# A change to a kernel

A Trainium2 kernel in raw Bass. Each change is traced through the code before it is run; then its result is given, and at the end why.

## The inputs

The reference program's inputs, by name, type and shape:

~~~text
x: float32 [32, 32, 128]
itok_B_0_63: int32 [32]
itok_B_0_2: int32 [32]
itok_B_0_7: int32 [32]
L0_cond_W: float32 [64, 128, 128]
L0_cond_b: float32 [64, 128]
L1_cond_W1: float32 [128, 32]
L1_cond_b1: float32 [32]
L1_cond_v: float32 [32]
L2_cond_weight: float32 [8, 128, 128]
L2_cond_bias: float32 [8, 128]
L3_cond_wi: float32 [512, 128]
L3_cond_wo: float32 [128, 512]
L3_cond_common_wi_a: float32 [16, 128]
L3_cond_common_wi_b: float32 [512, 16]
L3_cond_common_wo_a: float32 [16, 512]
L3_cond_common_wo_b: float32 [128, 16]
L3_cond_experts_wi_a: float32 [8, 16, 128]
L3_cond_experts_wi_b: float32 [8, 512, 16]
L3_cond_experts_wo_a: float32 [8, 16, 512]
L3_cond_experts_wo_b: float32 [8, 128, 16]
~~~

## The kernel

This version passes the check below. Parts that the changes do not touch are left out, as marked.

~~~python
from contextlib import ExitStack
import concourse.bass as bass
from concourse import mybir
# ... lines 4 to 9 stand in the diff
P = 128
ALPHA = 2.0
NEG_INF = -1e30
def build_program(nc, x, cat_ids, type_ids, expert_ids, W0, b0, W1, b1, v, W2, b2, wi, wo,
                  cwi_a, cwi_b, cwo_a, cwo_b, ewi_a, ewi_b, ewo_a, ewo_b, out):
    B, S, D = x.shape
    NCAT = W0.shape[0]
    A = W1.shape[1]
    E = W2.shape[0]
    F = wi.shape[0]
    R = cwi_a.shape[0]
    Q = P // S
    NT = B // Q
    NG = NT // 2
    GB = 2 * Q
    HT = NT // 2
    HB = B // 2
    HN = HT * P
    NC = F // P
# ... lines 29 to 42 stand in the diff
        RING = [bank[5], bank[6], bank[7]]
        ident = sb("ident", [P, P])
        quad = sb("quad", [P, Q, S])
        dist_all = sb("dist_all", [P, Q, S])
        dist_own = sb("dist_own", [P, Q, S])
        dist = sb("dist", [P, S])
        prow = sb("prow", [P, 1])
        krow = sb("krow", [KB, 1])
        oh_ids = sb("oh_ids", [KB, B], I32)
        oh_idf = sb("oh_idf", [KB, B])
        onehot = sb("onehot", [KB, NT, Q, S])
        ty_ids = sb("ty_ids", [P, B], I32)
        ty_f = sb("ty_f", [P, NT, Q])
# ... lines 56 to 68 stand in the diff
        ex_ids = sb("ex_ids", [P, B], I32)
        ex_f = sb("ex_f", [P, B])
        ex_off = sb("ex_off", [P, B])
# ... lines 72 to 77 stand in the diff
        b1_sb = sb("b1_sb", [P, 1])
        v_sb = sb("v_sb", [P, 1])
        v_blocks = sb("v_blocks", [P, Q, S])
        w2_nat = sb("w2_nat", [P, E, D])
        w2_t = sb("w2_t", [P, E, D])
        w2_sel = sb("w2_sel", [P, B, D])
        wi_nat = sb("wi_nat", [P, NC, D])
        wo_nat = sb("wo_nat", [P, P, NC])
        cwi_a_sb = sb("cwi_a_sb", [R, D])
        cwi_b_nat = sb("cwi_b_nat", [P, NC, R])
        cwo_a_sb = sb("cwo_a_sb", [R, P, NC])
        cwo_b_nat = sb("cwo_b_nat", [P, R])
# ... lines 90 to 94 left out
        cb_t = sb("cb_t", [R, NC + 1, P])
# ... lines 96 to 98 left out
        x0 = sb("x0", [P, NT, D])
        x0b = sb("x0b", [P, NT, D])
        b2tok = sb("b2tok", [P, NT, D])
        x0_t = sb("x0_t", [P, NT, P])
        x1 = sb("x1", [P, NT, D + 2])
        x1_t = sb("x1_t", [P, NT, P])
        attn = sb("attn", [P, NT, S])
        scores = sb("scores", [P, NT, S])
# ... lines 107 to 115 left out
        x2_t = sb("x2_t", [P, NT, P])
# ... lines 117 to 123 left out
        hid_lo = [sb(f"hid_lo{c}", [P, HN], F32R) for c in range(NC)]
        mlp_t = [sb(f"mlp_t{h}", [P, HN]) for h in range(2)]
# ... lines 126 to 132 stand in the diff
            "wi_in", "wo_in", "cwi_in", "cwo_in", "ewi_a_in", "ewi_b_in", "ewo_a_in", "ewo_b_in"))
        out_done = sem("out_done")
        ident_zeroed, ident_ready, quad_step, quad_ready, rows_ready, ones_ready, x2b_ready = (
            sem(n) for n in ("ident_zeroed", "ident_ready", "quad_step", "quad_ready", "rows_ready",
                             "ones_ready", "x2b_ready"))
        bias_zeroed, warm_done = sem("bias_zeroed"), sem("warm_done")
        ewi_b_ready = sem("ewi_b_ready")
        x0_turned, x1_turned, x2_turned, x3_turned = (sem(f"x{k}_turned") for k in range(4))
        w2_turned, cb_turned, prep_turned, bias_spread = (sem(n) for n in (
            "w2_turned", "cb_turned", "prep_turned", "bias_spread"))
        l0_done, attn_in, scores_done, pooled, l2_done = (sem(n) for n in (
            "l0_done", "attn_in", "scores_done", "pooled", "l2_done"))
        low_done, hid_done, low2_done, mlp_done, mlp_turned = (sem(n) for n in (
# ... lines 146 to 153 stand in the diff
            sem(n) for n in ("idf_ready", "onehot_ready", "ex_step", "ex_ready", "dist_step",
# ... lines 155 to 162 stand in the diff
        low_m, low_lo_ready, hid_lo_ready, low2_m, low2_lo_ready, out_ready = (sem(n) for n in (
            "low_m", "low_lo_ready", "hid_lo_ready", "low2_m", "low2_lo_ready", "out_ready"))
        def tiles(g):
            return slice(2 * g, 2 * g + 2)
        def group_bank(b, w=P):
            return b[:, 0:2 * w].rearrange("p (t n) -> p t n", t=2)
        x_tok = x.rearrange("b s d -> (b s) d").rearrange("(t p) d -> p t d", p=P)
        out_tok = out.rearrange("b s d -> (b s) d").rearrange("(t p) d -> p t d", p=P)
        cat_row = cat_ids.rearrange("(o b) -> o b", o=1)
        type_row = type_ids.rearrange("(o b) -> o b", o=1)
        expert_row = expert_ids.rearrange("(o b) -> o b", o=1)
        def gather_w0(eng, regs, ids, b_first, n, landed):
            eng.load(regs[:n], ids[0:1, b_first:b_first + n])
            for k in range(n):
                cat = eng.snap(regs[k], min_val=0, max_val=NCAT - 1)
                b = b_first + k
                eng.dma_start(w0_sb[:, b, :], W0[bass.ds(cat, 1), :, :].rearrange("o d h -> (o d) h"))\
                   .then_inc(landed[b // GB], 16)
        block = ctx.enter_context(nc.Block())
        @block.sync
        def _(sp):
            regs = [sp.alloc_register(f"sp_cat{k}") for k in range(GB)]
            sp.dma_start(oh_ids[0:NCAT, :], cat_row.partition_broadcast(NCAT)).then_inc(oh_in, 16)
# ... lines 186 to 196 stand in the diff
                    sp.wait_ge(out_ready, g + 1)
                    sp.dma_start(out_tok[:, tiles(g), :], out_sb[:, tiles(g), :]).then_inc(out_done, 16)
            sp.wait_ge(out_done, 16 * NG)
        @block.gpsimd
        def _(pool):
            regs = [pool.alloc_register(f"pool_cat{k}") for k in range(PG)]
            pool.memset(ident[:, :], 0.0).then_inc(ident_zeroed, 1)
            pool.wait_ge(ident_zeroed, 1)
            pool.affine_select(out=ident[:, :], in_=ident[:, :], compare_op=ALU.not_equal, fill=1.0, base=0,
                               pattern=[[-1, P]], channel_multiplier=1).then_inc(ident_ready, 1)
            pool.iota(krow[0:NCAT, :], [[0, 1]], 0, channel_multiplier=1,
                      allow_small_or_imprecise_dtypes=True).then_inc(rows_ready, 1)
            pool.wait_ge(rows_ready, 1)
# ... lines 210 to 216 stand in the diff
            pool.iota(dist_all[:, :, :], [[S, Q], [1, S]], 0, channel_multiplier=-1,
                      allow_small_or_imprecise_dtypes=True).then_inc(rows_ready, 1)
            pool.memset(quad[:, :, :], 1.0).then_inc(quad_step, 1)
            pool.wait_ge(quad_step, 1)
            pool.affine_select(out=quad[:, :, :], in_=quad[:, :, :], compare_op=ALU.is_ge, fill=0.0, base=0,
                               pattern=[[-S, Q], [0, S]], channel_multiplier=1).then_inc(quad_step, 1)
# ... lines 223 to 239 stand in the diff
            for g in range(NG):
                pool.wait_ge(b2tok_ready, g + 1)
                pool.wait_ge(x2_ready, 2 * (g + 1))
                pool.tensor_tensor(x2b[:, tiles(g), :], x2[:, tiles(g), :], b2tok[:, tiles(g), :],
                                   ALU.add).then_inc(x2b_ready, 1)
        @block.tensor
        def _(pe):
            def turn_x(src, g, b, done):
# ... lines 248 to 258 stand in the diff
                    mm = pe.matmul(b[:, k * 2 * D:(k + 1) * 2 * D],
                                   onehot[:, 2 * g + k, :, :].rearrange("k q s -> k (q s)"),
                                   bias_rows[:, :], start=True, stop=True)
                mm.then_inc(bias_spread, 1)
            def turn_w2(n, b):
                for k in range(4):
                    mm = pe.transpose(b[:, k * P:k * P + P], w2_nat[:, 4 * n + k, :], ident[:, :])
                mm.then_inc(w2_turned, 1)
            def rows_times(src_t, w, g, done):
                for k in range(2):
                    for q in range(Q):
                        t = 2 * g + k
                        mm = pe.matmul(MIX[g][q * S:q * S + S, k * D:k * D + D], src_t[:, t, q * S:q * S + S],
# ... lines 272 to 283 stand in the diff
                turn_x(x1, g, TURN[g], x1_turned)
            def attn_product(g):
                pe.wait_ge(x1_t_ready, g + 1)
                for q in range(Q):
                    mm = pe.matmul(MIX[g][q * S:q * S + S, 0:2 * S].rearrange("p (t l) -> p t l", t=2),
                                   w1_sb[:, :], x1_t[:, tiles(g), q * S:q * S + S], start=True, stop=True)
                mm.then_inc(attn_in, 1)
            def score_product(g):
                pe.wait_ge(attn_ready, g + 1)
                for q in range(Q):
                    mm = pe.matmul(MIX[g][q * S:q * S + S, 0:2 * S].rearrange("p (t l) -> p t l", t=2),
                                   v_blocks[:, q, :], attn[:, tiles(g), :], start=True, stop=True)
                mm.then_inc(scores_done, 1)
            def pool_rows(g):
                pe.wait_ge(probs_ready, g + 1)
                pe.wait_ge(ones_ready, 1)
                for k in range(2):
                    mm = pe.matmul(MIX[g][:, 256 * k:256 * k + D + 1],
                                   probs_b[:, 2 * g + k, :, :].rearrange("p q j -> p (q j)"),
                                   x1[:, 2 * g + k, 0:D + 1], start=True, stop=True)
                mm.then_inc(pooled, 1)
            def turn_x2(g):
                pe.wait_ge(x2_ready, 2 * (g + 1))
# ... lines 307 to 314 stand in the diff
                turn_x(x3, g, TURN[g], x3_turned)
            def three(acc, w, col, hi, lo, first, last):
                w_hi, w_lo = split[w]
                c = slice(col * P, col * P + P)
                pe.matmul(acc, w_hi[:, c], hi, start=first, stop=False, skip_group_check=True)
# ... lines 320 to 336 left out
            def hidden_dense(h, c):
                wait_ring(h, c + 1)
                three(ring(h, c + 1), "wi", c, half(x3_hi, h), half(x3_lo, h), True, False)
            def hidden_low(h, c):
                if c == 0:
                    pe.wait_ge(low_hi_ready, h + 1)
                    pe.wait_ge(low_lo_ready, h + 1)
                three(ring(h, c + 1), "ewi_b", c, low_hi[0][h][:, :], low_lo[0][h][:, :], False, True)\
                    .then_inc(hid_done, 1)
            def out_low(h, c):
# ... lines 347 to 350 left out
                mm = three(LOW2[:, :], "ewo_a", c, hid_hi[c][:, :], hid_lo[c][:, :], c == 0, c == NC - 1)
                if c == NC - 1:
                    mm.then_inc(low2_done, 1)
            def out_dense(h, c):
                if c == 0 and h == 1:
                    pe.wait_ge(mlp_copied, 2)
                mm = three(OUT[:, :], "wo", c, hid_hi[c][:, :], hid_lo[c][:, :], c == 0, False)
                mm.then_inc(hid_used, 1)
# ... lines 359 to 363 left out
            def turn_mlp(h):
                pe.wait_ge(x3_lo_ready, NG)
                for g in (2 * h, 2 * h + 1):
                    pe.wait_ge(mlp_copied, g + 1)
                    if h == 1:
                        pe.wait_ge(out_ready, g - 1)
                    for k in range(2):
# ... lines 371 to 468 stand in the diff
            pool_rows(2)
            out_low(0, 3)
            out_dense(0, 1)
            pe.wait_ge(x2_ready, 6)
            pool_rows(3)
# ... lines 474 to 494 left out
            for c in range(1, NC):
                out_low(1, c)
            for c in range(1, NC):
                out_dense(1, c)
            out_expert(1)
# ... lines 500 to 515 stand in the diff
                   .then_inc(b2tok_ready, 1)
            def attn_tanh(g):
                act.wait_ge(attn_in, g + 1)
                act.activation(attn[:, tiles(g), :].rearrange("p t l -> p (t l)"), MIX[g][:, 0:2 * S], ACT.Tanh,
                               bias=b1_sb[:, :]).then_inc(attn_ready, 1)
            def exp_scores(g):
                act.wait_ge(below_t_ready, g + 1)
                act.activation(probs_t[:, tiles(g), :].rearrange("p t l -> p (t l)"),
                               below_t[:, tiles(g), :].rearrange("p t l -> p (t l)"), ACT.Exp).then_inc(exp_ready, 1)
            def x3_high(g):
                act.wait_ge(x3_turned, g + 1)
                act.copy(x3_hi[:, 2 * P * g:2 * P * (g + 1)], TURN[g][:, 0:2 * P]).then_inc(x3_hi_ready, 1)
# ... lines 528 to 538 left out
            def copy_mlp(h):
                act.wait_ge(mlp_done, h + 1)
                for k in range(2):
                    c = slice(2 * P * k, 2 * P * (k + 1))
                    act.copy(mlp_t[h][:, c], OUT[:, c]).then_inc(mlp_copied, 1)
# ... lines 544 to 546 left out
            act.dma_start(bias_rows[0:NCAT, 0:D], b0).then_inc(bias_in, 16)
            act.dma_start(oh_ids[NCAT:KB, :], expert_row.partition_broadcast(E)).then_inc(oh_in, 16)
            act.dma_start(bias_rows[NCAT:KB, D:2 * D], b2).then_inc(bias_in, 16)
            act.dma_start(ty_ids[:, :], type_row.partition_broadcast(P)).then_inc(ty_in, 16)
# ... lines 551 to 594 stand in the diff
            exp_scores(3)
            copy_turned(x2_t, TURN[2], 2, 0, x2_turned, x2_t_ready)
            low_high(1, 0, low2_m, low2_hi_ready)
            copy_turned(x2_t, TURN[3], 3, 0, x2_turned, x2_t_ready)
# ... lines 599 to 603 left out
                hidden_high(1, c)
            low_high(1, 1, low2_m, low2_hi_ready)
# ... lines 606 to 617 stand in the diff
                dve.wait_ge(x_in[g // 2], 16)
                dve.wait_ge(bias_spread, g + 1)
                dve.tensor_tensor(x0b[:, tiles(g), :], b[:, :].rearrange("p (t n) -> p t n", t=2)[:, :, 0:D],
                                  x0[:, tiles(g), :], ALU.add).then_inc(x0b_ready, 1)
            def make_x1(g):
                dve.wait_ge(l0_done, g + 1)
                dve.wait_ge(x0b_ready, g + 1)
                dve.tensor_tensor(x1[:, tiles(g), 0:D], group_bank(MIX[g]), x0b[:, tiles(g), :], ALU.add)\
                   .then_inc(x1_ready, 1)
# ... lines 627 to 633 stand in the diff
                dve.tensor_tensor(below[:, t, :], scores[:, t, :], top[:, t].unsqueeze(2).to_broadcast([P, 2, S]),
                                  ALU.subtract).then_inc(below_ready, 1)
                dve.wait_ge(below_ready, g + 1)
                dve.transpose(below_t[:, t, :].rearrange("p t l -> p (t l)"),
                              below[:, t, :].rearrange("p t l -> p (t l)")).then_inc(below_t_ready, 1)
            def block_probs(g):
                dve.wait_ge(exp_ready, g + 1)
                for k in range(2):
                    ins = dve.tensor_tensor(probs_b[:, 2 * g + k, :, :],
                                            probs_t[:, 2 * g + k, :].unsqueeze(1).to_broadcast([P, Q, S]),
                                            quad[:, :, :], ALU.mult)
                ins.then_inc(probs_ready, 1)
            def make_x2(g):
# ... lines 647 to 657 left out
            def make_x3(g):
                dve.wait_ge(l2_done, g + 1)
                dve.wait_ge(x2b_ready, g + 1)
                dve.tensor_tensor(x3[:, tiles(g), :], group_bank(MIX[g]), x2b[:, tiles(g), :], ALU.add)\
                   .then_inc(x3_ready, 1)
            def x3_low(g):
                c = slice(2 * P * g, 2 * P * (g + 1))
                dve.wait_ge(x3_hi_ready, g + 1)
                dve.tensor_tensor(x3_lo[:, c], TURN[g][:, 0:2 * P], x3_hi[:, c].bitcast(F32), ALU.subtract)\
                   .then_inc(x3_lo_ready, 1)
            def prep_low(n, w, b, width):
                dve.wait_ge(prep_hi, n + 1)
                dve.tensor_tensor(split[w][1][:, :], b[:, 0:width], split[w][0][:, :].bitcast(F32), ALU.subtract)\
                   .then_inc(prep_lo, 1)
# ... lines 672 to 681 left out
            def hidden_lo(h, c):
                dve.wait_ge(hid_hi_ready, 4 * h + c + 1)
                dve.scalar_tensor_tensor(out=hid_lo[c][:, :], in0=RING[(5 * h + c + 1) % 3][:, :], scalar=0.0,
                                         in1=hid_hi[c][:, :].bitcast(F32), op0=ALU.max, op1=ALU.subtract)\
                   .then_inc(hid_lo_ready, 1)
            def finish(h):
                for g in (2 * h, 2 * h + 1):
# ... lines 689 to 694 stand in the diff
            dve.tensor_copy(oh_idf[:, :], oh_ids[:, :]).then_inc(idf_ready, 1)
            dve.wait_ge(idf_ready, 1)
            dve.wait_ge(rows_ready, 2)
            for h in range(2):
# ... lines 699 to 709 stand in the diff
            dve.wait_ge(ty_in, 16)
            dve.tensor_copy(ty_f[:, :, :].rearrange("p t q -> p (t q)"), ty_ids[:, :]).then_inc(ty_step, 1)
# ... lines 712 to 744 stand in the diff
            dve.scalar_tensor_tensor(out=cnt_a[:, :], in0=is_ty[:, 1, :], scalar=seen[:, 1:2], in1=cnt_b[:, :],
                                     op0=ALU.mult, op1=ALU.add).then_inc(cnt_step, 1)
            dve.wait_ge(cnt_step, 4)
# ... lines 748 to 811 stand in the diff
            mask_low(0, 1, RING[2], low_done, low_m)
# ... lines 813 to 839 left out
~~~

## The check

Each version is built for the chip and then run in the instruction-level simulator with its race detector on. The run must end, and the outputs must be finite and agree with the reference within bounds. A version can fail by a data race, a semaphore race, a deadlock, NaN or inf, wrong values, a read of memory that it has not written, or a refusal by the build. The simulator fills memory that was never written with NaN and refuses most reads of bytes that still belong to an earlier tile.

## Change 1, to the kernel above

~~~diff
--- before.py
+++ after.py
@@ -4,6 +4,7 @@
 F32 = mybir.dt.float32
 F32R = mybir.dt.float32r
 I32 = mybir.dt.int32
+BF16 = mybir.dt.bfloat16
 ALU = mybir.AluOpType
 ACT = mybir.ActivationFunctionType
 AX_X = mybir.AxisListType.X
@@ -29,14 +30,14 @@
     assert D == P and S == 32 and A == 32 and E * R == P and HN == 512 and NT == 8 and NC == 4
     KB = NCAT + E
     DYN = 4
-    PG = 2
+    PG = 4
     with ExitStack() as ctx:
         def sb(name, shape, dt=F32):
             return ctx.enter_context(nc.sbuf_tensor(name, shape, dt))
         def sem(name):
             return ctx.enter_context(nc.semaphore(name))
         bank = [ctx.enter_context(nc.psum_tensor(f"bank{i}", [P, 512], F32)) for i in range(8)]
-        BIAS = [bank[0], bank[1], bank[3], bank[4]]
+        BIAS = [bank[3], bank[4], bank[5], bank[5]]
         TURN = [bank[0], bank[1], bank[0], bank[1]]
         MIX = [bank[2], bank[3], bank[2], bank[2]]
         LOW2, OUT = bank[3], bank[4]
@@ -56,13 +57,12 @@
         ty_own = sb("ty_own", [P, NT, Q])
         ty = sb("ty", [P, NT])
         is_ty = sb("is_ty", [P, 3, NT])
-        hide = sb("hide", [P, 3, S])
+        hide_sign = sb("hide_sign", [P, NT])
+        own = sb("own", [P, S])
         seen = sb("seen", [P, 2])
-        hide_a = sb("hide_a", [P, NT, S])
-        hide_b = sb("hide_b", [P, NT, S])
-        hide_c = sb("hide_c", [P, NT, S])
-        hide_ab = sb("hide_ab", [P, NT, S])
-        mask = sb("mask", [P, NT, S])
+        hide_side = sb("hide_side", [P, NT, S])
+        hide_own = sb("hide_own", [P, NT, S])
+        hidden = sb("hidden", [P, NT, S])
         cnt_a = sb("cnt_a", [P, NT])
         cnt_b = sb("cnt_b", [P, NT])
         cnt = sb("cnt", [P, NT])
@@ -72,6 +72,7 @@
         ex_le = sb("ex_le", [P, B])
         ex_mask = sb("ex_mask", [P, B])
         warm = sb("warm", [1, 1])
+        busy = sb("busy", [P, 512], BF16)
         bias_rows = sb("bias_rows", [KB, 2 * D])
         w0_sb = sb("w0_sb", [P, B, D])
         w1_sb = sb("w1_sb", [P, A])
@@ -126,7 +127,7 @@
         out_sb = sb("out_sb", [P, NT, D])
         x_in = [sem(f"x_in{h}") for h in range(2)]
         w0_in = [sem(f"w0_in{g}") for g in range(NG)]
-        w0_in_pool = [sem(f"w0_in_pool{g}") for g in range(NG)]
+        w0_in_pool = [sem("w0_in_pool")]
         oh_in, ty_in, ex_in, w1_in, b1_in, v_in, w2_in, bias_in = (sem(n) for n in (
             "oh_in", "ty_in", "ex_in", "w1_in", "b1_in", "v_in", "w2_in", "bias_in"))
         wi_in, wo_in, cwi_in, cwo_in, ewi_a_in, ewi_b_in, ewo_a_in, ewo_b_in = (sem(n) for n in (
@@ -146,8 +147,8 @@
             "low_done", "hid_done", "low2_done", "mlp_done", "mlp_turned"))
         x0_t_ready, x1_t_ready, x2_t_ready, x3_hi_ready = (sem(n) for n in (
             "x0_t_ready", "x1_t_ready", "x2_t_ready", "x3_hi_ready"))
-        w2_t_act, w2_sel_act, prep_hi, b2tok_ready, attn_ready, exp_ready = (sem(n) for n in (
-            "w2_t_act", "w2_sel_act", "prep_hi", "b2tok_ready", "attn_ready", "exp_ready"))
+        w2_t_ready, w2_sel_act, prep_hi, b2tok_ready, attn_ready, exp_ready = (sem(n) for n in (
+            "w2_t_ready", "w2_sel_act", "prep_hi", "b2tok_ready", "attn_ready", "exp_ready"))
         low_hi_ready, hid_hi_ready, low2_hi_ready, mlp_copied = (sem(n) for n in (
             "low_hi_ready", "hid_hi_ready", "low2_hi_ready", "mlp_copied"))
         idf_ready, onehot_ready, ex_step, ex_ready, dist_step, dist_ready, ty_step, mask_step = (
@@ -155,8 +156,8 @@
                              "dist_ready", "ty_step", "mask_step"))
         mask_ready, cnt_step, cnt_ready, v_ready, cb_ready, prep_lo, x0b_ready = (sem(n) for n in (
             "mask_ready", "cnt_step", "cnt_ready", "v_ready", "cb_ready", "prep_lo", "x0b_ready"))
-        w2_t_dve, w2_sel_dve, x1_ready, masked, top_ready, below_ready, below_t_ready = (sem(n) for n in (
-            "w2_t_dve", "w2_sel_dve", "x1_ready", "masked", "top_ready", "below_ready", "below_t_ready"))
+        busy_ready, w2_sel_dve, x1_ready, masked, top_ready, below_ready, below_t_ready = (sem(n) for n in (
+            "busy_ready", "w2_sel_dve", "x1_ready", "masked", "top_ready", "below_ready", "below_t_ready"))
         probs_ready, den_ready, rden_ready, x2_ready, x3_ready, x3_lo_ready = (sem(n) for n in (
             "probs_ready", "den_ready", "rden_ready", "x2_ready", "x3_ready", "x3_lo_ready"))
         hid_used = sem("hid_used")
@@ -186,11 +187,12 @@
             sp.dma_start(x0[:, 0:HT, :], x_tok[:, 0:HT, :]).then_inc(x_in[0], 16)
             gather_w0(sp, regs, cat_row, 0, GB - PG, w0_in)
             sp.wait_ge(oh_in, 32)
-            gather_w0(sp, regs, oh_ids, GB, GB - PG, w0_in)
+            gather_w0(sp, regs, oh_ids, GB, GB, w0_in)
+            sp.dma_start(x0[:, HT:NT, :], x_tok[:, HT:NT, :]).then_inc(x_in[1], 16)
             sp.dma_start(wi_nat[:, :, :], wi.rearrange("(p c) d -> p c d", c=NC)).then_inc(wi_in, 16)
+            gather_w0(sp, regs, oh_ids, 2 * GB, GB, w0_in)
             sp.dma_start(wo_nat[:, :, :], wo.rearrange("d (p c) -> d p c", c=NC)).then_inc(wo_in, 16)
-            for g in range(2, NG):
-                gather_w0(sp, regs, oh_ids, GB * g, GB, w0_in)
+            gather_w0(sp, regs, oh_ids, 3 * GB, GB, w0_in)
             for h in range(2):
                 for k in range(2):
                     g = 2 * h + k
@@ -210,7 +212,6 @@
             pool.iota(krow[NCAT:KB, :], [[0, 1]], 0, channel_multiplier=1,
                       allow_small_or_imprecise_dtypes=True).then_inc(rows_ready, 1)
             gather_w0(pool, regs, cat_row, GB - PG, PG, w0_in_pool)
-            pool.dma_start(x0[:, HT:NT, :], x_tok[:, HT:NT, :]).then_inc(x_in[1], 16)
             pool.wait_ge(rows_ready, 2)
             pool.iota(prow[:, :], [[0, 1]], 0, channel_multiplier=1,
                       allow_small_or_imprecise_dtypes=True).then_inc(rows_ready, 1)
@@ -223,17 +224,15 @@
             pool.wait_ge(quad_step, 2)
             pool.affine_select(out=quad[:, :, :], in_=quad[:, :, :], compare_op=ALU.is_ge, fill=0.0, base=S - 1,
                                pattern=[[S, Q], [0, S]], channel_multiplier=-1).then_inc(quad_ready, 1)
-            gather_w0(pool, regs, cat_row, 2 * GB - PG, PG, w0_in_pool)
             pool.dma_start(w2_nat[:, :, :], W2.rearrange("e o h -> o e h")).then_inc(w2_in, 16)
             pool.dma_start(ewi_b_nat[:, :, :, :], ewi_b.rearrange("e (p c) r -> p e c r", c=NC)).then_inc(ewi_b_in, 16)
             pool.dma_start(cwi_b_nat[:, :, :], cwi_b.rearrange("(p c) r -> p c r", c=NC)).then_inc(cwi_in, 16)
             pool.dma_start(cwi_a_sb[:, :], cwi_a).then_inc(cwi_in, 16)
             pool.dma_start(ewo_b_nat[:, :, :], ewo_b.rearrange("e d r -> d e r")).then_inc(ewo_b_in, 16)
             pool.dma_start(ewi_a_nat[:, :], ewi_a.rearrange("e r d -> (e r) d")).then_inc(ewi_a_in, 16)
-            pool.dma_start(cwo_b_nat[:, :], cwo_b).then_inc(cwo_in, 16)
             pool.dma_start(ewo_a_nat[:, :, :], ewo_a.rearrange("e r (p c) -> (e r) p c", c=NC)).then_inc(ewo_a_in, 16)
             pool.dma_start(cwo_a_sb[:, :, :], cwo_a.rearrange("r (p c) -> r p c", c=NC)).then_inc(cwo_in, 16)
-            pool.dma_start(ex_ids[:, :], expert_row.partition_broadcast(P)).then_inc(ex_in, 16)
+            pool.dma_start(cwo_b_nat[:, :], cwo_b).then_inc(cwo_in, 16)
             pool.wait_ge(ewi_b_in, 16)
             pool.tensor_copy(ewi_b_sb[:, :, :, :].rearrange("p c e r -> p e c r"), ewi_b_nat[:, :, :, :])\
                 .then_inc(ewi_b_ready, 1)
@@ -248,11 +247,13 @@
                 for k in range(2):
                     mm = pe.transpose(b[:, k * P:k * P + P], src[:, 2 * g + k, 0:D], ident[:, :])
                 mm.then_inc(done, 1)
-            def turn_x0(g, b, col):
-                if g % 2 == 0:
-                    pe.wait_ge(x_in[g // 2], 16)
-                for k in range(2):
-                    mm = pe.transpose(b[:, col + k * P:col + k * P + P], x0[:, 2 * g + k, :], ident[:, :])
+            def keep_busy(n, b):
+                for _ in range(n):
+                    pe.matmul(b[:, :], busy[:, 0:P], busy[:, :], start=True, stop=True, skip_group_check=True)
+            def turn_x0(h):
+                pe.wait_ge(x_in[h], 16)
+                for k in range(HT):
+                    mm = pe.transpose(bank[5][:, k * P:k * P + P], x0[:, HT * h + k, :], ident[:, :])
                 mm.then_inc(x0_turned, 1)
             def spread_bias(g, b):
                 for k in range(2):
@@ -272,12 +273,12 @@
                                        w[:, Q * t + q, :], start=True, stop=True)
                 mm.then_inc(done, 1)
             def layer0(g):
-                if g < 2:
-                    pe.wait_ge(w0_in[g], 16 * (GB - PG))
-                    pe.wait_ge(w0_in_pool[g], 16 * PG)
+                if g == 0:
+                    pe.wait_ge(w0_in[0], 16 * (GB - PG))
+                    pe.wait_ge(w0_in_pool[0], 16 * PG)
                 else:
                     pe.wait_ge(w0_in[g], 16 * GB)
-                pe.wait_ge(x0_t_ready, g + 1)
+                pe.wait_ge(x0_t_ready, g // 2 + 1)
                 rows_times(x0_t, w0_sb, g, l0_done)
             def turn_x1(g):
                 pe.wait_ge(x1_ready, g + 1)
@@ -307,8 +308,9 @@
                 turn_x(x2, g, TURN[g], x2_turned)
             def layer2(g):
                 pe.wait_ge(x2_t_ready, g + 1)
-                pe.wait_ge(w2_sel_act, (g + 1) * GB // 2)
-                pe.wait_ge(w2_sel_dve, (g + 1) * GB // 2)
+                pe.wait_ge(w2_sel_act, Q * (g + 1) if g < 2 else GB * g)
+                if g < 2:
+                    pe.wait_ge(w2_sel_dve, Q * (g + 1))
                 rows_times(x2_t, w2_sel, g, l2_done)
             def turn_x3(g):
                 pe.wait_ge(x3_ready, g + 1)
@@ -371,98 +373,114 @@
                         t = 2 * (g % 2) + k
                         mm = pe.transpose(TURN[g][:, k * P:k * P + P], mlp_t[h][:, t * P:t * P + P], ident[:, :])
                     mm.then_inc(mlp_turned, 1)
+            def prep_wi(c):
+                pe.matmul(bank[6][:, c * P:c * P + P], wi_nat[:, c, :], ident[:, :], start=True, stop=False)
+                mm = pe.matmul(bank[6][:, c * P:c * P + P], cwi_a_sb[:, :], cb_t[:, c, :], start=False, stop=True)
+                if c == NC - 1:
+                    mm.then_inc(prep_turned, 1)
+            def prep_wo(c):
+                pe.matmul(bank[4][:, c * P:c * P + P], wo_nat[:, :, c], ident[:, :], start=True, stop=False)
+                mm = pe.matmul(bank[4][:, c * P:c * P + P], cwo_a_sb[:, :, c], cb_t[:, NC, :], start=False, stop=True)
+                if c == NC - 1:
+                    mm.then_inc(prep_turned, 1)
+            pe.wait_ge(busy_ready, 1)
+            keep_busy(10, bank[0])
             pe.wait_ge(ident_ready, 1)
-            turn_x0(0, bank[5], 0)
-            turn_x0(1, bank[6], 0)
+            turn_x0(0)
+            pe.wait_ge(onehot_ready, 1)
+            pe.wait_ge(bias_in, 32)
+            spread_bias(0, BIAS[0])
+            spread_bias(1, BIAS[1])
             pe.wait_ge(onehot_ready, 2)
-            pe.wait_ge(bias_in, 32)
-            for g, b in enumerate(BIAS):
-                spread_bias(g, b)
             pe.wait_ge(x0_t_ready, 1)
-            turn_x0(2, bank[5], 0)
-            turn_x0(3, bank[5], 256)
+            spread_bias(2, BIAS[2])
+            keep_busy(4, bank[0])
             layer0(0)
             pe.wait_ge(w2_in, 16)
-            pe.wait_ge(x0_t_ready, 2)
             turn_w2(0, bank[7])
             turn_w2(1, bank[6])
-            pe.wait_ge(x0b_ready, 4)
-            pe.wait_ge(b2tok_ready, 4)
             turn_x1(0)
-            pe.wait_ge(w1_in, 16)
-            attn_product(0)
-            layer0(1)
             pe.wait_ge(cwi_in, 32)
-            pe.wait_ge(ewi_a_in, 16)
+            pe.wait_ge(b2tok_ready, 2)
             for c in range(NC):
                 mm = pe.transpose(bank[4][0:R, c * P:c * P + P], cwi_b_nat[:, c, :], ident[:, :])
             mm.then_inc(cb_turned, 1)
+            pe.wait_ge(w1_in, 16)
+            attn_product(0)
+            keep_busy(2, bank[1])
             score_product(0)
+            pe.wait_ge(b2tok_ready, 1)
+            layer0(1)
+            pool_rows(0)
             turn_x1(1)
-            attn_product(1)
-            score_product(1)
             pe.wait_ge(wi_in, 16)
             pe.wait_ge(cb_ready, 1)
-            pe.wait_ge(w2_t_dve, 1)
-            for c in range(NC):
-                pe.matmul(bank[6][:, c * P:c * P + P], wi_nat[:, c, :], ident[:, :], start=True, stop=False)
-                mm = pe.matmul(bank[6][:, c * P:c * P + P], cwi_a_sb[:, :], cb_t[:, c, :], start=False, stop=True)
-            mm.then_inc(prep_turned, 1)
-            pool_rows(0)
+            pe.wait_ge(w2_t_ready, 2)
+            prep_wi(0)
+            attn_product(1)
+            turn_x2(0)
+            prep_wi(1)
+            score_product(1)
+            layer2(0)
+            prep_wi(2)
+            prep_wi(3)
+            turn_x3(0)
             pe.wait_ge(ewi_b_ready, 1)
-            pe.wait_ge(w2_t_act, 1)
             for c in range(NC):
                 mm = pe.transpose(bank[7][:, c * P:c * P + P], ewi_b_sb[:, c, :, :].rearrange("p e r -> p (e r)"), ident[:, :])
             mm.then_inc(prep_turned, 1)
-            turn_x2(0)
             pool_rows(1)
+            pe.wait_ge(b2tok_ready, 3)
+            spread_bias(3, BIAS[3])
+            pe.wait_ge(ewi_a_in, 16)
             pe.wait_ge(ewo_b_in, 16)
             pe.wait_ge(cwo_in, 32)
             pe.transpose(bank[4][:, 0:P], ewi_a_nat[:, :], ident[:, :])
             pe.transpose(bank[4][:, P:2 * P], ewo_b_nat[:, :, :].rearrange("p e r -> p (e r)"), ident[:, :])
             pe.transpose(bank[4][0:R, 2 * P:3 * P], cwo_b_nat[:, :], ident[:, :]).then_inc(prep_turned, 1)
-            layer2(0)
             turn_x2(1)
+            pe.wait_ge(b2tok_ready, 4)
+            turn_x0(1)
+            layer2(1)
+            turn_x3(1)
             pe.wait_ge(ewo_a_in, 16)
-            pe.wait_ge(x0_t_ready, 4)
+            pe.wait_ge(x0_t_ready, 2)
             for c in range(NC):
                 mm = pe.transpose(bank[5][:, c * P:c * P + P], ewo_a_nat[:, :, c], ident[:, :])
             mm.then_inc(prep_turned, 1)
-            layer2(1)
-            turn_x3(0)
+            pe.wait_ge(x3_ready, 1)
+            layer0(2)
             pe.wait_ge(wo_in, 16)
             pe.wait_ge(cb_ready, 2)
             pe.wait_ge(prep_lo, 3)
             for c in range(NC):
-                pe.matmul(bank[4][:, c * P:c * P + P], wo_nat[:, :, c], ident[:, :], start=True, stop=False)
-                mm = pe.matmul(bank[4][:, c * P:c * P + P], cwo_a_sb[:, :, c], cb_t[:, NC, :], start=False, stop=True)
-            mm.then_inc(prep_turned, 1)
-            turn_x3(1)
-            pe.wait_ge(prep_lo, 5)
+                prep_wo(c)
+            pe.wait_ge(prep_lo, 4)
             low_rank(0)
             hidden_dense(0, 0)
             hidden_dense(0, 1)
             hidden_dense(0, 2)
-            layer0(2)
             hidden_low(0, 0)
-            pe.wait_ge(x1_ready, 3)
-            layer0(3)
-            hidden_low(0, 1)
             pe.wait_ge(x3_lo_ready, 2)
             turn_x1(2)
+            pe.wait_ge(x1_ready, 3)
+            attn_product(2)
+            hidden_low(0, 1)
+            pe.wait_ge(attn_ready, 3)
+            score_product(2)
             hidden_low(0, 2)
+            pe.wait_ge(masked, 3)
+            layer0(3)
+            out_low(0, 0)
             turn_x1(3)
-            attn_product(2)
-            out_low(0, 0)
-            pe.wait_ge(attn_ready, 3)
+            pe.wait_ge(prep_lo, 5)
+            out_dense(0, 0)
+            hidden_dense(0, 3)
+            pe.wait_ge(x1_ready, 4)
             attn_product(3)
-            out_dense(0, 0)
+            hidden_low(0, 3)
             pe.wait_ge(attn_ready, 4)
-            score_product(2)
-            hidden_dense(0, 3)
-            pe.wait_ge(masked, 3)
             score_product(3)
-            hidden_low(0, 3)
             out_low(0, 1)
             out_low(0, 2)
             pe.wait_ge(masked, 4)
@@ -500,16 +518,19 @@
             turn_mlp(1)
         @block.scalar
         def _(act):
-            regs = [act.alloc_register(f"act_ex{k}") for k in range(DYN)]
+            regs = [act.alloc_register(f"act_ex{k}") for k in range(B)]
             def copy_turned(dst, b, g, col, turned, ready):
                 act.wait_ge(turned, g + 1)
                 act.copy(dst[:, tiles(g), :].rearrange("p t n -> p (t n)"), b[:, col:col + 2 * P]).then_inc(ready, 1)
-            def select_w2(g):
-                act.load(regs, expert_row[0:1, GB * g:GB * g + DYN])
-                for k in range(DYN):
-                    e = act.snap(regs[k], min_val=0, max_val=E - 1)
+            def select_w2(g, n):
+                for k in range(n):
+                    e = act.snap(regs[GB * g + k], min_val=0, max_val=E - 1)
                     act.copy(w2_sel[:, GB * g + k, :], w2_t[:, bass.ds(e, 1), :].rearrange("p o n -> p (o n)"))\
                        .then_inc(w2_sel_act, 1)
+            def copy_x0(h):
+                act.wait_ge(x0_turned, h + 1)
+                act.copy(x0_t[:, HT * h:HT * h + HT, :].rearrange("p t n -> p (t n)"), bank[5][:, :])\
+                   .then_inc(x0_t_ready, 1)
             def keep_b2(g, b):
                 act.wait_ge(x0b_ready, g + 1)
                 act.copy(b2tok[:, tiles(g), :], b[:, :].rearrange("p (t n) -> p t n", t=2)[:, :, D:2 * D])\
@@ -551,44 +572,50 @@
             act.dma_start(w1_sb[:, :], W1).then_inc(w1_in, 16)
             act.dma_start(b1_sb[:, :], b1.rearrange("(u a o) -> u a o", u=1, o=1).to_broadcast([Q, A, 1])).then_inc(b1_in, 16)
             act.dma_start(v_sb[:, :], v.rearrange("(u a o) -> u a o", u=1, o=1).to_broadcast([Q, A, 1])).then_inc(v_in, 16)
-            copy_turned(x0_t, bank[5], 0, 0, x0_turned, x0_t_ready)
-            copy_turned(x0_t, bank[6], 1, 0, x0_turned, x0_t_ready)
-            for g, b in enumerate(BIAS):
-                keep_b2(g, b)
-            act.wait_ge(x0_turned, 4)
-            copy_turned(x0_t, bank[5], 2, 0, x0_turned, x0_t_ready)
-            copy_turned(x0_t, bank[5], 3, 256, x0_turned, x0_t_ready)
-            act.wait_ge(w2_turned, 1)
-            act.copy(w2_t[:, 0:4, :].rearrange("p e n -> p (e n)"), bank[7][:, :]).then_inc(w2_t_act, 1)
+            act.dma_start(ex_ids[:, :], expert_row.partition_broadcast(P)).then_inc(ex_in, 16)
+            copy_x0(0)
+            act.wait_ge(ex_in, 16)
+            act.load(regs, ex_ids[0:1, :])
+            keep_b2(0, BIAS[0])
+            keep_b2(1, BIAS[1])
+            for n, b in enumerate((bank[7], bank[6])):
+                act.wait_ge(w2_turned, n + 1)
+                act.copy(w2_t[:, 4 * n:4 * n + 4, :].rearrange("p e n -> p (e n)"), b[:, :]).then_inc(w2_t_ready, 1)
             copy_turned(x1_t, TURN[0], 0, 0, x1_turned, x1_t_ready)
-            act.wait_ge(w2_t_act, 1)
-            act.wait_ge(w2_t_dve, 1)
-            select_w2(0)
+            act.wait_ge(cb_turned, 1)
+            act.activation(cb_t[:, 0:NC, :].rearrange("r c n -> r (c n)"), bank[4][0:R, :], ACT.Copy, scale=ALPHA)\
+               .then_inc(cb_ready, 1)
             act.wait_ge(b1_in, 16)
             attn_tanh(0)
-            select_w2(1)
+            act.wait_ge(w2_t_ready, 2)
+            select_w2(0, Q)
+            exp_scores(0)
             copy_turned(x1_t, TURN[1], 1, 0, x1_turned, x1_t_ready)
             attn_tanh(1)
-            exp_scores(0)
+            copy_turned(x2_t, TURN[0], 0, 0, x2_turned, x2_t_ready)
+            select_w2(1, Q)
+            exp_scores(1)
             prep_high(0, "wi", bank[6], NC * P)
-            exp_scores(1)
+            x3_high(0)
+            keep_b2(2, BIAS[2])
             prep_high(1, "ewi_b", bank[7], NC * P)
-            copy_turned(x2_t, TURN[0], 0, 0, x2_turned, x2_t_ready)
+            keep_b2(3, BIAS[3])
             prep_high(2, "small", bank[4], 2 * P)
+            act.activation(cb_t[:, NC, :], bank[4][0:R, 2 * P:3 * P], ACT.Copy, scale=ALPHA).then_inc(cb_ready, 1)
             copy_turned(x2_t, TURN[1], 1, 0, x2_turned, x2_t_ready)
+            copy_x0(1)
+            x3_high(1)
             prep_high(3, "ewo_a", bank[5], NC * P)
-            x3_high(0)
-            x3_high(1)
+            select_w2(2, GB)
             prep_high(4, "wo", bank[4], NC * P)
-            select_w2(2)
-            select_w2(3)
             low_high(0, 0, low_m, low_hi_ready)
+            copy_turned(x1_t, TURN[2], 2, 0, x1_turned, x1_t_ready)
+            attn_tanh(2)
             hidden_high(0, 0)
             hidden_high(0, 1)
-            copy_turned(x1_t, TURN[2], 2, 0, x1_turned, x1_t_ready)
+            select_w2(3, GB)
             hidden_high(0, 2)
             copy_turned(x1_t, TURN[3], 3, 0, x1_turned, x1_t_ready)
-            attn_tanh(2)
             attn_tanh(3)
             hidden_high(0, 3)
             exp_scores(2)
@@ -606,12 +633,11 @@
             copy_mlp(1)
         @block.vector
         def _(dve):
-            regs = [dve.alloc_register(f"dve_ex{k}") for k in range(DYN)]
+            regs = [dve.alloc_register(f"dve_ex{k}") for k in range(GB)]
             def select_w2(g):
-                first = GB * g + DYN
-                dve.load(regs, expert_row[0:1, first:first + DYN])
-                for k in range(DYN):
-                    e = dve.snap(regs[k], min_val=0, max_val=E - 1)
+                first = GB * g + Q
+                for k in range(Q):
+                    e = dve.snap(regs[Q * g + k], min_val=0, max_val=E - 1)
                     dve.tensor_copy(w2_sel[:, first + k, :], w2_t[:, bass.ds(e, 1), :].rearrange("p o n -> p (o n)"))\
                        .then_inc(w2_sel_dve, 1)
             def add_b0(g, b):
@@ -627,7 +653,8 @@
             def below_top(g):
                 t = tiles(g)
                 dve.wait_ge(scores_done, g + 1)
-                dve.tensor_tensor(scores[:, t, :], group_bank(MIX[g], S), mask[:, t, :], ALU.add).then_inc(masked, 1)
+                dve.scalar_tensor_tensor(out=scores[:, t, :], in0=hidden[:, t, :], scalar=NEG_INF,
+                                         in1=group_bank(MIX[g], S), op0=ALU.mult, op1=ALU.add).then_inc(masked, 1)
                 dve.wait_ge(masked, g + 1)
                 dve.tensor_reduce(top[:, t], scores[:, t, :], AX_X, ALU.max).then_inc(top_ready, 1)
                 dve.wait_ge(top_ready, g + 1)
@@ -689,6 +716,7 @@
                     dve.wait_ge(mlp_turned, g + 1)
                     dve.tensor_tensor(out_sb[:, tiles(g), :], group_bank(TURN[g]), x3[:, tiles(g), :],
                                       ALU.add).then_inc(out_ready, 1)
+            dve.memset(busy[:, :], 0.0).then_inc(busy_ready, 1)
             dve.memset(x1[:, :, D:D + 2], 1.0).then_inc(ones_ready, 1)
             dve.memset(bias_rows[:, :], 0.0).then_inc(bias_zeroed, 1)
             dve.wait_ge(oh_in, 32)
@@ -699,11 +727,10 @@
                 dve.tensor_scalar(onehot[:, HT * h:HT * h + HT, :, :].rearrange("p t q s -> p (t q) s"),
                                   oh_idf[:, HB * h:HB * h + HB].unsqueeze(2).to_broadcast([KB, HB, S]),
                                   krow[:, :], None, ALU.is_equal).then_inc(onehot_ready, 1)
-            for g, b in enumerate(BIAS):
-                add_b0(g, b)
             dve.wait_ge(rows_ready, 4)
             dve.wait_ge(quad_ready, 1)
             dve.tensor_tensor(dist_own[:, :, :], dist_all[:, :, :], quad[:, :, :], ALU.mult).then_inc(dist_step, 1)
+            add_b0(0, BIAS[0])
             dve.wait_ge(dist_step, 1)
             dve.tensor_reduce(dist[:, :], dist_own[:, :, :].rearrange("p q l -> p l q"), AX_X, ALU.add)\
                .then_inc(dist_ready, 1)
@@ -712,33 +739,35 @@
             dve.wait_ge(ty_step, 1)
             dve.tensor_tensor(ty_own[:, :, :], ty_f[:, :, :], quad[:, :, 0].unsqueeze(1).to_broadcast([P, NT, Q]),
                               ALU.mult).then_inc(ty_step, 1)
+            dve.wait_ge(dist_ready, 1)
+            dve.tensor_scalar(own[:, :], dist[:, :], 0.0, None, ALU.is_equal).then_inc(mask_step, 1)
             dve.wait_ge(ty_step, 2)
             dve.tensor_reduce(ty[:, :], ty_own[:, :, :], AX_X, ALU.add).then_inc(ty_step, 1)
-            dve.wait_ge(dist_ready, 1)
-            for n, op in enumerate((ALU.is_gt, ALU.is_lt, ALU.is_equal)):
-                dve.tensor_scalar(hide[:, n, :], dist[:, :], 0.0, NEG_INF, op, ALU.mult).then_inc(mask_step, 1)
             dve.tensor_scalar(seen[:, 0:1], dist[:, 0:1], -1.0, 1.0, ALU.mult, ALU.add).then_inc(cnt_step, 1)
             dve.tensor_scalar(seen[:, 1:2], dist[:, 0:1], float(S), None, ALU.add).then_inc(cnt_step, 1)
             dve.wait_ge(ty_step, 3)
             dve.tensor_scalar(is_ty[:, 0, :], ty[:, :], 0.0, None, ALU.is_equal).then_inc(ty_step, 1)
             dve.tensor_scalar(is_ty[:, 1, :], ty[:, :], 1.0, None, ALU.is_equal).then_inc(ty_step, 1)
+            add_b0(1, BIAS[1])
             dve.wait_ge(ty_step, 5)
             dve.scalar_tensor_tensor(out=cnt_a[:, :], in0=is_ty[:, 0, :], scalar=1.0, in1=is_ty[:, 1, :],
                                      op0=ALU.mult, op1=ALU.add).then_inc(ty_step, 1)
+            dve.scalar_tensor_tensor(out=hide_sign[:, :], in0=is_ty[:, 0, :], scalar=1.0, in1=is_ty[:, 1, :],
+                                     op0=ALU.mult, op1=ALU.subtract).then_inc(mask_step, 1)
             dve.wait_ge(ty_step, 6)
             dve.tensor_scalar(is_ty[:, 2, :], cnt_a[:, :], -1.0, 1.0, ALU.mult, ALU.add).then_inc(ty_step, 1)
+            dve.wait_ge(mask_step, 2)
+            dve.tensor_tensor(hide_side[:, :, :], hide_sign[:, :].unsqueeze(2).to_broadcast([P, NT, S]),
+                              dist[:, :].unsqueeze(1).to_broadcast([P, NT, S]), ALU.mult).then_inc(mask_step, 1)
             dve.wait_ge(ty_step, 7)
-            dve.wait_ge(mask_step, 3)
-            for n, part in enumerate((hide_a, hide_b, hide_c)):
-                dve.tensor_tensor(part[:, :, :], is_ty[:, n, :].unsqueeze(2).to_broadcast([P, NT, S]),
-                                  hide[:, n, :].unsqueeze(1).to_broadcast([P, NT, S]), ALU.mult).then_inc(mask_step, 1)
-            dve.wait_ge(mask_step, 5)
-            dve.tensor_tensor(hide_ab[:, :, :], hide_a[:, :, :], hide_b[:, :, :], ALU.add).then_inc(mask_step, 1)
-            dve.wait_ge(mask_step, 7)
-            dve.tensor_tensor(mask[:, :, :], hide_ab[:, :, :], hide_c[:, :, :], ALU.add).then_inc(mask_ready, 1)
+            dve.tensor_tensor(hide_own[:, :, :], is_ty[:, 2, :].unsqueeze(2).to_broadcast([P, NT, S]),
+                              own[:, :].unsqueeze(1).to_broadcast([P, NT, S]), ALU.mult).then_inc(mask_step, 1)
             dve.wait_ge(v_in, 16)
             dve.tensor_scalar(v_blocks[:, :, :], quad[:, :, :], v_sb[:, :], None, ALU.mult).then_inc(v_ready, 1)
             make_x1(0)
+            dve.wait_ge(mask_step, 4)
+            dve.scalar_tensor_tensor(out=hidden[:, :, :], in0=hide_side[:, :, :], scalar=0.0, in1=hide_own[:, :, :],
+                                     op0=ALU.is_gt, op1=ALU.add).then_inc(mask_ready, 1)
             dve.wait_ge(cnt_step, 2)
             dve.tensor_scalar(cnt_b[:, :], is_ty[:, 0, :], seen[:, 0:1], None, ALU.mult).then_inc(cnt_step, 1)
             dve.wait_ge(cnt_step, 3)
@@ -748,64 +777,57 @@
             dve.scalar_tensor_tensor(out=cnt[:, :], in0=is_ty[:, 2, :], scalar=float(S - 1), in1=cnt_a[:, :],
                                      op0=ALU.mult, op1=ALU.add).then_inc(cnt_ready, 1)
             dve.wait_ge(ex_in, 16)
+            for g in range(2):
+                dve.load(regs[Q * g:Q * g + Q], ex_ids[0:1, GB * g + Q:GB * g + GB])
+            dve.wait_ge(mask_ready, 1)
+            below_top(0)
+            dve.wait_ge(w2_t_ready, 2)
+            select_w2(0)
+            block_probs(0)
+            make_x1(1)
+            dve.wait_ge(cnt_ready, 1)
+            make_x2(0)
+            select_w2(1)
+            below_top(1)
+            make_x3(0)
+            block_probs(1)
+            prep_low(0, "wi", bank[6], NC * P)
+            x3_low(0)
+            make_x2(1)
+            add_b0(2, BIAS[2])
+            prep_low(1, "ewi_b", bank[7], NC * P)
+            add_b0(3, BIAS[3])
+            prep_low(2, "small", bank[4], 2 * P)
+            make_x3(1)
             dve.tensor_copy(ex_f[:, :], ex_ids[:, :]).then_inc(ex_step, 1)
             dve.wait_ge(ex_step, 1)
             dve.tensor_scalar(ex_off[:, :], ex_f[:, :], float(R), prow[:, :], ALU.mult, ALU.subtract).then_inc(ex_step, 1)
             dve.wait_ge(ex_step, 2)
             dve.tensor_scalar(ex_le[:, :], ex_off[:, :], 0.0, ALPHA, ALU.is_le, ALU.mult).then_inc(ex_step, 1)
+            x3_low(1)
             dve.wait_ge(ex_step, 3)
             dve.scalar_tensor_tensor(out=ex_mask[:, :], in0=ex_off[:, :], scalar=float(1 - R), in1=ex_le[:, :],
                                      op0=ALU.is_ge, op1=ALU.mult).then_inc(ex_ready, 1)
-            dve.wait_ge(w2_turned, 2)
-            dve.tensor_copy(w2_t[:, 4:8, :].rearrange("p e n -> p (e n)"), bank[6][:, :]).then_inc(w2_t_dve, 1)
-            make_x1(1)
-            dve.wait_ge(w2_t_act, 1)
-            dve.wait_ge(w2_t_dve, 1)
-            select_w2(0)
-            dve.wait_ge(cb_turned, 1)
-            dve.tensor_scalar(cb_t[:, 0:NC, :].rearrange("r c n -> r (c n)"), bank[4][0:R, :], ALPHA, None, ALU.mult)\
-               .then_inc(cb_ready, 1)
-            dve.wait_ge(mask_ready, 1)
-            below_top(0)
-            select_w2(1)
-            block_probs(0)
-            below_top(1)
-            block_probs(1)
-            prep_low(0, "wi", bank[6], NC * P)
-            dve.wait_ge(cnt_ready, 1)
-            make_x2(0)
-            prep_low(1, "ewi_b", bank[7], NC * P)
-            make_x2(1)
-            dve.wait_ge(prep_turned, 3)
-            dve.wait_ge(prep_hi, 3)
-            dve.tensor_scalar(cb_t[:, NC, :], bank[4][0:R, 2 * P:3 * P], ALPHA, None, ALU.mult).then_inc(cb_ready, 1)
-            prep_low(2, "small", bank[4], 2 * P)
-            make_x3(0)
             prep_low(3, "ewo_a", bank[5], NC * P)
-            make_x3(1)
-            x3_low(0)
-            x3_low(1)
-            prep_low(4, "wo", bank[4], NC * P)
+            make_x1(2)
             dve.wait_ge(ex_ready, 1)
             mask_low(0, 0, RING[0], low_done, low_m)
-            select_w2(2)
             low_low(0, 0, low_hi_ready, low_lo_ready)
-            make_x1(2)
             hidden_lo(0, 0)
+            below_top(2)
+            hidden_lo(0, 1)
+            prep_low(4, "wo", bank[4], NC * P)
+            hidden_lo(0, 2)
             make_x1(3)
-            hidden_lo(0, 1)
-            select_w2(3)
-            hidden_lo(0, 2)
-            below_top(2)
+            block_probs(2)
             hidden_lo(0, 3)
             below_top(3)
-            block_probs(2)
+            make_x2(2)
             block_probs(3)
-            make_x2(2)
+            make_x2(3)
             mask_low(1, 0, LOW2, low2_done, low2_m)
-            make_x2(3)
+            make_x3(2)
             low_low(1, 0, low2_hi_ready, low2_lo_ready)
-            make_x3(2)
             make_x3(3)
             x3_low(2)
             x3_low(3)
~~~

### Trace

**Step 1. The diff, in order.**
- `BF16` is added and PG goes from 2 to 4. BIAS becomes banks 3, 4, 5, 5.
- The mask buffers become `hide_sign`, `own`, `hide_side`, `hide_own`, `hidden`. `busy` is added.
- `w0_in_pool` shrinks to one semaphore. `w2_t_act` and `w2_t_dve` become `w2_t_ready`. `busy_ready` is added.
- SP: gathers 1 to 3 are whole groups, and the second x0 load moves here.
- Pool: the second gather, the x0 load and the `ex_ids` load go; the cwo_b load moves.
- PE: `keep_busy` is added, x0 turns in halves through bank 5, prep_wi and prep_wo are split, and the order is new.
- ACT: 32 registers are loaded from `ex_ids`. ACT now does all w2_t copies and both cb_t copies (bank 4). Groups 2 and 3 of w2_sel are all ACT's.
- DVE: eight registers, a new mask, a new order, no cb_t work.

**Step 2. Do the gather counts match?** With Q=4, NT=8, B=32 and GB=8, SP puts 4 DMAs on `w0_in[0]` and Pool puts 4 (b = 4..7, index 0) on `w0_in_pool[0]`. `layer0(0)` waits `16 * (GB - PG)` = 64 and `16 * PG` = 64. Groups 1..3 wait 128 from eight SP DMAs each. The counts agree.

**Step 3. Selected W2 rows.** ACT's `select_w2(0, Q)` fills rows 0..3 and `select_w2(1, Q)` rows 8..11. Groups 2 and 3 fill 16..23 and 24..31. ACT totals are 4, 8, 16, 24. `layer2` waits Q*1=4, 8, GB*2=16, 24. DVE loads ids 4..7 and 12..15 into regs 0..3 and 4..7 after `dve.wait_ge(ex_in, 16)`, and fills rows 4..7 and 12..15, giving 4 and 8. Both engines wait `w2_t_ready` 2 first. ACT's 32 registers are a large allocation; the Trainium skill does not say how many there are.

**Step 4. The mask.** `hide_sign` is +1 for type 0, -1 for type 1, and 0 for type 2. `hide_side > 0` thus marks dist>0 for type 0 and dist<0 for type 1; `hide_own` marks dist=0 for type 2. These are the old three parts. mask_step runs own 1, sign 2, side 3, own product 4; the waits are 2 and 4, and `hide_own` also waits `ty_step` 7. `below_top` reads one PSUM operand and one SBUF operand, which is legal. The values agree.

**Step 5. Bank 5 early.** `turn_x0(0)` fills it; `pe.wait_ge(x0_t_ready, 1)` precedes `spread_bias(2, BIAS[2])`. Before `spread_bias(3, …)` PE waits `b2tok_ready` 3, and `keep_b2` itself waits `x0b_ready`, so DVE's read is done too. `turn_x0(1)` waits `b2tok_ready` 4, and the ewo_a transposes wait `x0_t_ready` 2. `low_rank(0)` waits `prep_lo` 4. This chain is closed.

**Step 6. Banks 0, 1, 2, 3, 6, 7.**
- `keep_busy` uses banks 0 and 1 before any other engine reads them, and `busy` is written under `busy_ready`.
- Bank 6 is free after `w2_t_ready` 2; each prep_wi group opens and closes before the next `start=True`, so a cleared bit harms nothing.
- `layer0(1)` in bank 3 follows `b2tok_ready` 2.
- `layer0(2)` in bank 2 follows `x3_ready` 1, and `layer0(3)` follows `masked` 3.
- `turn_x1(2)` in bank 0 follows `x3_lo_ready` 2.

**Step 7. Does the new order deadlock?**
- First round: PE's `turn_x2(0)` needs make_x2(0), which needs pooled 1, issued before it. `below_top(1)` needs `score_product(1)`, which needs ACT's `attn_tanh(1)`, placed before x2's copy.
- Middle: `b2tok_ready` 3 needs add_b0(2), after make_x2(1), which needs `pool_rows(1)`, issued just before that wait.
- Late: `block_probs(2)` needs exp_scores(2), after hidden_high(0,3). PE's `hidden_low(0, 3)` follows `attn_product(3)`, whose make_x1(3) comes before `block_probs(2)` on DVE.

The body of wait_ring is left out. No cycle shows in the printed lines.

**Step 8. Bank 4, first use.** add_b0(1) then keep_b2(1) read it in turn. PE's cwi_b transposes wait `b2tok_ready` 2. ACT alone reads it for `cb_t[:, 0:NC, :]` after `cb_turned`. The small transposes come after PE's `cb_ready` 1. This holds.

**Step 9. Bank 4, second use.** PE writes columns 0..383 and raises `prep_turned` to 3. ACT then runs, one after the other:
`prep_high(2, "small", bank[4], 2 * P)`
`act.activation(cb_t[:, NC, :], bank[4][0:R, 2 * P:3 * P], ACT.Copy, scale=ALPHA).then_inc(cb_ready, 1)`
DVE runs `prep_low(2, "small", bank[4], 2 * P)`, whose gate is `dve.wait_ge(prep_hi, n + 1)`, that is prep_hi 3, followed by a read of `b[:, 0:width]`, columns 0..255 of bank 4.

Is ACT's cb_t read ordered against that DVE read? prep_hi 3 rises when prep_high(2) completes, before the cb_t activation has completed. DVE does not wait for `cb_ready` 2; only PE does, before prep_wo. ACT does not wait for `prep_lo` 3. Nothing orders the two.

They use different columns, but R = 128/8 = 16, so the activation touches partitions 0..15 of bank 4 and DVE touches all 128: the same bank, quadrant 0. The Trainium skill's PSUM page states that two engines on one bank × quadrant collide, ScalarE read with VectorE read included, at disjoint columns too, with wrong data for the readers.

The removed block had cb_t on DVE behind `dve.wait_ge(prep_hi, 3)`, and then prep_low(2) on that same engine, so ACT was done and DVE followed itself. Moving cb_t to ACT lost this order. The `keep_b2` wait on `x0b_ready`, between two reads of one bank with no data between them, serves the same need.

**Step 10. Do the timings meet?** Before prep_low(2), DVE runs add_b0(3), which ACT's keep_b2(3) waits for; keep_b2(3) precedes prep_high(2). DVE therefore normally stands waiting at prep_hi 3 and starts just as ACT goes to its next instruction, the cb_t activation. Overlap is the ordinary case.

**Step 11. Remaining pairs.** x3_high and x3_low on one bank are ordered by `x3_hi_ready`. prep_high(4) and prep_low(4) are ordered by prep_hi 5, and ACT does not return to bank 4 until copy_mlp. `out_dense(0, 0)` waits `prep_lo` 5. SBUF growth is negative: about 2 KiB of mask and 384 bytes go, 1 KiB of `busy` comes. Nothing further appears.

**Step 12. Weighing.** One fault stands: ACT's cb_t read and DVE's prep_low(2) read of bank 4, unordered and likely overlapping. The lesser risks are the 32-register load, on which the Trainium skill is silent, and a detector that lets two reads share a bank. The forecast is a PSUM bank conflict reported as a data race.

Verdict before the run: it fails with a data race (chance of passing: 10 in 100).

### Result

The version failed with a data race.

~~~text
PsumBankConflict: PSUM bank conflict (core 0): DVE READ(bank4) and the earlier Activation READ(bank4) both use PSUM bank 4, partitions 0-31, and nothing orders them: the earlier instruction is Activation instruction #37 and engine DVE is only synchronized with Activation instructions through #36.
Prior Instruction I-919 : ACT Activation out=[dt.float32@cb_t_set+512:[[640, 16], [1, 128]]] in=[dt.float32@bank4_set+256:[[512, 16], [1, 128]], 0, 2, 0] func=ActivationFunctionType.Copy  update:S[cb_ready]++1
Current Instruction I-1318 : DVE TensorTensor wait:S[prep_hi]>=3 out=[dt.float32r@small_lo_set:[[256, 128], [1, 256]]] in=[dt.float32@bank4_set:[[512, 128], [1, 256]], dt.float32@small_hi_set:[[256, 128], [1, 256]]] op=AluOpType.subtract  update:S[prep_lo]++1
Prior Instruction Traceback:
  File 
~~~

## Trying a fix

Step 9 found this fault. Prior I-919 is ACT's Copy of `bank[4][0:R, 2 * P:3 * P]`, raising `cb_ready`; current I-1318 is DVE's `prep_low(2, ...)` subtract, which waits only for `prep_hi` 3. DVE must also wait for `cb_ready` 2. The message's traceback is cut.

~~~diff
--- before.py
+++ after.py
@@ -798,4 +798,5 @@
             prep_low(1, "ewi_b", bank[7], NC * P)
             add_b0(3, BIAS[3])
+            dve.wait_ge(cb_ready, 2)
             prep_low(2, "small", bank[4], 2 * P)
             make_x3(1)
~~~

Only ACT raises `cb_ready`, once per `cb_t` copy, so count 2 means the second read of bank 4 has completed. That copy needs nothing from DVE beyond `add_b0(3)`, already issued, so no cycle arises. No space is added. The other printed bank handovers and the late order close on a recount. What remains is a second fault behind the first, in the later half that the run had not reached or in left-out lines. Chance of passing: 84 in 100.

The patched version passed the check.

The run confirms that the race is gone and that the added wait causes no deadlock; the patched version was not run on a chip. The patch cures the fault without taking back any part of the change. It gives up only the overlap of ACT's second `cb_t` copy with DVE's `prep_low(2, ...)`, which are the two reads that had to be kept apart. The printed lines show no other place to mend.

## Why change 1 failed

The rule, stated in the message and on the Trainium skill's PSUM page, is that two engines on one bank × quadrant must be ordered, reads against reads included. Before the change DVE did both later reads itself, behind `dve.wait_ge(prep_hi, 3)`, so ACT was finished. The results of a chip run would be at risk where the reads overlap: that page measures the error and wrong data for ScalarE against VectorE reads.

The trace in hindsight. The forecast was right, and step 9 decided it. Step 10's overlap is an argument about timing that the run did not measure. Step 12's doubt, a detector that lets two reads share a bank, was settled by the message.

Step 11 gives an incomplete sum: "about 2 KiB of mask and 384 bytes go, 1 KiB of `busy` comes". Five NT×S buffers of 1024 bytes become three, and `hide` at 384 bytes goes; against that come `busy` at 1024, and also `own` at 128 and `hide_sign` at 32. The net is 1248 bytes less per partition, so "negative" holds.

The pass of the patched version settles, for build and simulator, the 32 registers of step 3 and the deadlock question of step 7, which rested on wait_ring's unseen body.

To carry over. When a PSUM access moves to another engine, check that it is ordered, one way or the other, against every access that a different engine still makes to that bank × quadrant, even if both only read and the columns differ. A wait on a semaphore raised by the instruction before the moved access does not put the waiting engine after that access.
